# A change to a kernel

A Trainium2 kernel in raw Bass. Each change is traced through the code before it is run; then its result is given, and at the end why.

## The inputs

From the reference program:

~~~python
kernel_name = 'mk_decoder_postln_d1_seqx_r8_9a57c4'
~~~

The reference program's inputs, by name, type and shape:

~~~text
x: float32 [2, 256, 512]
ctx_4096: float32 [2, 512, 512]
L0_attn_ln_w: float32 [512]
L0_attn_ln_b: float32 [512]
L0_attn_Wq: float32 [512, 512]
L0_attn_Wk: float32 [128, 512]
L0_attn_Wv: float32 [128, 512]
L0_attn_Wo: float32 [512, 512]
L0_xattn_x1_scale: float32 [1]
L0_xattn_x1_zp: float32 [1]
L0_xattn_x2_scale: float32 [1]
L0_xattn_x2_zp: float32 [1]
L0_ffn_gate_qweight: int32 [64, 1376]
L0_ffn_gate_scales: float32 [4, 1376]
L0_ffn_gate_qzeros: int32 [4, 172]
L0_ffn_gate_g_idx: int32 [512]
L0_ffn_up_qweight: int32 [64, 1376]
L0_ffn_up_scales: float32 [4, 1376]
L0_ffn_up_qzeros: int32 [4, 172]
L0_ffn_up_g_idx: int32 [512]
L0_ffn_down_qweight: int32 [172, 512]
L0_ffn_down_scales: float32 [10, 512]
L0_ffn_down_qzeros: int32 [10, 64]
L0_ffn_down_g_idx: int32 [1376]
~~~

## The kernel

This version passes the check below. Parts that the changes do not touch are left out, as marked.

~~~python
from contextlib import ExitStack
import concourse.bass as bass
from concourse import mybir
F32, BF16, FP16, I32 = mybir.dt.float32, mybir.dt.bfloat16, mybir.dt.float16, mybir.dt.int32
ALU, ACT, AX = mybir.AluOpType, mybir.ActivationFunctionType, mybir.AxisListType
P = 128
B, S, D = 2, 256, 512
TILES = B * S // P
TPB = S // P
DC = D // P
HEADS, KV, DH = 32, 8, 16
REP = HEADS // KV
QKC = (HEADS + KV) * DH // P
WQ, WK, WV = 0, HEADS * DH, (HEADS + KV) * DH
WALL = (HEADS + 2 * KV) * DH
HALF = P // 2
QKW = P + HALF
SET = 8
SETS = HEADS // SET
PAIRS = SET // 2
KROWS = 4 * DH + 2
INTER = 1376
FC = -(-INTER // P)
GU, GD = D // P, INTER // P
MAGIC = 12582912.0
QB = 127.0
LN_EPS = 1e-5
ACT_MIN = 1e-5
PIECES = [(0, 512), (512, 512), (1024, INTER - 1024)]
def fwidth(j):
    return min(P, INTER - j * P)
def down_rows(j):
    if j < 8:
        return j, 8
    if j < 10:
        return 1024 + (j - 8), 2
    return 1280, 1
def gather_units():
    return [("gu", (m, c, p)) for p in range(len(PIECES)) for m in (1, 0) for c in range(DC)] + \
           [("down", j) for j in range(FC)]
def post_steps(b):
    return [(k, b) for k in ("attn_max", "attn_round", "attn_T", "attn_proj", "attn_ln", "ln_round", "ln_T",
                             "ctx_mm", "ctx_ln", "x2_T")]
SLOTS = B * SETS * PAIRS
MAX_LEAD = 8
SPLIT_END_AT = 4
CTX_REST_AT = 12
GU_SLOTS = 16
POST_FIRST, POST_END = 2, 8
DOWN_FIRST = 4
FFN_FIRST, FFN_EARLY = 8, 8
FILL = (1, 1, 0, 2, 1, 1, 1, 1, 1, 2)
DOWN_EARLY = 1
DOWN_CUTS = [(0, 4), (4, 8), (8, FC)]
def spread(steps, first, last):
    return [(first + n * (last - first) // len(steps), step) for n, step in enumerate(steps)]
def make_plan():
    ctx = [("ctx_op", (b, part, k)) for b in range(B) for part in range(2) for k in range(4)]
    plan = [("const", 0), ("wsum", 0), ("ln1_stats", 0), ("ln1", 0), ("xqT", 0), ("xqT", 1), ("ln1_stats", 1),
            ("wscale", 0), ("ln1", 1)] + ctx[:3] + [("xqT", 2)] + ctx[3:4] + [("xqT", 3)] + ctx[4:10] + \
           [("weights", 0), ("rowscale", 0), ("rowscale", 1), ("indices", 0)]
    ctx = ctx[10:]
    between = [("v", t) for t in range(TILES)] + [("onehots", n) for n in range(3)]
    for b in range(B):
        for c in (QKC - 1, *range(QKC - 1)):
            plan += [("qk", (b, c))] + between[:1]
            between = between[1:]
            if (b, c) in ((1, QKC - 4), (1, QKC - 3), (1, QKC - 2)):
                plan += [("scale_power", c - (QKC - 4))] + ctx[:1]
                ctx = ctx[1:]
    plan += [("qk_end", 0)]
    plan += [("split", 0)] + ctx[:2] + [("ints", 0)]
    ctx = ctx[2:]
    maxima = [("max", (s, q, pair)) for s in range(B * SETS) for q in range(TPB) for pair in range(PAIRS)]
    def max_steps(first, last):
        out = []
        for kind, (s, q, pair) in maxima[first:last]:
            out.append((kind, (s, q, pair)))
            if (q, pair) == (0, 0) and s >= 1:
                out.append(("maxT", s - 1))
            if pair == PAIRS - 1:
                out.append(("max_end", (s, q)))
        if first < len(maxima) <= last:
            out.append(("maxT", B * SETS - 1))
        return out
    extra = {z: [] for z in range(SLOTS + 1)}
    gather = gather_units()
    gu, down = gather[:6 * 4], gather[6 * 4:]
    half = SLOTS // B
    for z, step in spread(gu, 0, GU_SLOTS) + spread(post_steps(0), half + POST_FIRST, half + POST_END) + \
            spread(down, max(GU_SLOTS, half + DOWN_FIRST), SLOTS):
        extra[z].append(step)
    ffn = [("ffn", (0, j)) for j in range(FC)]
    for z, step in spread(ffn[:FFN_EARLY], half + FFN_FIRST, SLOTS):
        extra[z].append(step)
    ffn = ffn[FFN_EARLY:]
    lead = max_steps(0, 2 * MAX_LEAD)
    for n, step in enumerate(lead):
        plan += [step]
        if n == SPLIT_END_AT:
            plan += [("split_end", 0)]
        elif n == CTX_REST_AT:
            plan += ctx
    for z in range(SLOTS):
        ms = max_steps(2 * (z + MAX_LEAD), 2 * (z + MAX_LEAD) + 2)
        st, e, values = [("st", (z // 2, z % 2))], [x for x in extra[z] if x[0] != "ffn"], []
        if z % 2 == 0 and z >= 2:
            values += [("pv", z // 2 - 1)]
# ... lines 109 to 119 left out
    fill = ffn[:]
    for u in range(TPB):
        fill += [("down_mm", (0, u, c)) for c in range(3)] + [("down_out", (0, u))]
    for n, step in enumerate(post):
        plan += [step] + fill[:FILL[n]]
        fill = fill[FILL[n]:]
# ... lines 126 to 133 left out
    for step in plan:
        if step[0] in ("gu", "down"):
            out += late + [("pre", step)]
            late = [step]
        elif step[0] in ("max", "norm", "attn_max", "attn_proj", "ctx_mm"):
            out += [step] + late
            late = []
        elif step[0] in ("st", "ffn", "down_mm"):
# ... lines 142 to 146 left out
def decoder_layer(nc, x, ctx, wT, woT, ln_w, ln_b, qscal, gidx, sc_all, zq_all, qg, qu, qd, cst, shifts, out):
    plan = make_plan()
    with ExitStack() as stack:
        def sb(name, shape, dt):
            return stack.enter_context(nc.sbuf_tensor(name, shape, dt))
        def sem(name):
            return stack.enter_context(nc.semaphore(name))
# ... lines 154 to 157 left out
        region_a = sb("region_a", [P, FC * 2 * S], F32)
        w_raw = region_a[:, 0:DC * WALL].rearrange("p (c n) -> p c n", c=DC)
# ... lines 160 to 168 left out
                           for n in range(2))
        wo_q = sb("wo_q", [P, DC, D], BF16)
        qk_stack = sb("qk_stack", [P, B, HEADS + KV, S], FP16)
        w_f32 = region_a[:, FC * 2 * S - 2 * D - 128:FC * 2 * S - 128].rearrange("p (a n) -> p a n", a=2)
        w_down = [region_a[:, FC * S + j * D:FC * S + (j + 1) * D] for j in range(DOWN_EARLY)] + \
                 [qk_stack[:, :, :, :].rearrange("p b h t -> p (b h t)")[:, 2 * j * D:2 * (j + 1) * D].bitcast(F32)
                  for j in range(FC - DOWN_EARLY)]
        probs = sb("probs", [P, 2, PAIRS * 2 * S], F32)
# ... lines 177 to 213 left out
        row_s = sb("row_s", [P, TILES, 4], F32)
# ... lines 215 to 221 left out
        ones = probs_flat[:, 2 * D - P:2 * D]
        diag = probs_flat[:, 0:TILES * P].rearrange("p (u t) -> p u t", u=TILES)
        w_abs = probs_flat[:, DC * D:2 * DC * D].rearrange("p (c n) -> p c n", c=DC)
        def w_halves(m, c, piece):
            n0, nn = PIECES[piece]
            both = w_gu[:, m, c, n0:n0 + nn].bitcast(FP16)
            return both[:, 0:nn], both[:, nn:2 * nn]
        def tmp16(u):
            return tmp[:, u, 0, 0:D // 2].bitcast(BF16)
# ... lines 231 to 234 left out
        inv_n = small[:, 4:8]
        wsum = small[:, 8:12]
        wmean = small[:, 12:16]
        wscale = small[:, 16:20]
# ... lines 239 to 248 left out
        st_bank = stack.enter_context(nc.psum_tensor("st_bank", [P, 4, 512], F32))
        dve_bank = [stack.enter_context(nc.psum_tensor(f"dve_bank{i}", [P, 512], F32)) for i in range(2)]
        pv_bank = stack.enter_context(nc.psum_tensor("pv_bank", [P, 512], F32))
        act_bank = stack.enter_context(nc.psum_tensor("act_bank", [P, 512], F32))
        in_x, in_w, in_wo = [sem(f"in_x{b}") for b in range(B)], sem("in_w"), sem("in_wo")
# ... lines 254 to 259 left out
        bank_full, bank_free = sem("bank_full"), sem("bank_free")
        abank_full, abank_done = sem("abank_full"), sem("abank_done")
        wsum_ready, wscale_ready, w_scaled = sem("wsum_ready"), sem("wscale_ready"), sem("w_scaled")
        w_ready = sem("w_ready")
        const_ready = sem("const_ready")
        var_ready, rstd_ready = sem("var_ready"), sem("rstd_ready")
        norm_ready, scaled_ready = sem("norm_ready"), sem("scaled_ready")
        diag_ready, vscale_ready = sem("diag_ready"), sem("vscale_ready")
        rowq_ready = sem("rowq_ready")
        halves_ready = sem("halves_ready")
        scratch_ready = [[sem(f"scratch_ready{b}_{g}") for g in range(3)] for b in range(B)]
# ... lines 271 to 290 left out
        scratch = nc.dram_tensor("qk_scratch", [B, QKC, 2, P, S], FP16, kind="Internal").ap()
        units = gather_units()
        qk_steps = [i for kind, i in plan if kind == "qk"]
        st_items, n = {}, 0
        for kind, i in plan:
# ... lines 296 to 299 left out
        for kind, i in plan:
            if kind == "ffn":
                ffn_items[i] = n
            if kind in ("wscale", "rowscale", "qk", "ctx_sum", "max", "norm", "ffn") or \
                    (kind == "scale_power" and i >= 1) or (kind == "down_mm" and i[0] > 0 and i[2] == 0):
                n += 1
            if kind in ("attn_proj", "ctx_mm"):
                n += TPB
        def wait_taken(eng, item):
            eng.wait_ge(pair_free[item % 2], item // 2 + 1)
        def wait_exp(eng, n, part):
            wait_taken(eng, st_items["st", (n, part)])
        block = stack.enter_context(nc.Block())
        taken = {}
        n = 0
        for kind, i in plan:
# ... lines 316 to 319 left out
        def unit_size(unit):
            kind, i = unit
            return (P, PIECES[i[2]][1]) if kind == "gu" else (fwidth(i), D)
        class Ring:
            def __init__(self, slots):
                self.n, self.slots = 0, slots
            def fill(self, eng, free):
                if self.n >= self.slots:
                    eng.wait_ge(free, self.n - self.slots + 1)
                self.n += 1
                return (self.n - 1) % self.slots
            def take(self, eng, full):
                self.n += 1
                eng.wait_ge(full, self.n)
                return (self.n - 1) % self.slots
        class Pairs:
            def __init__(self):
                self.n = 0
            def fill(self, pe):
                if self.n >= 2:
                    pe.wait_ge(pair_free[self.n % 2], self.n // 2)
                self.n += 1
                return (self.n - 1) % 2
            def take(self, eng=None):
                self.n += 1
                if eng is not None:
                    eng.wait_ge(pair_full, self.n)
                return (self.n - 1) % 2
        @block.sync
        def _(sp):
            xt = x.rearrange("b (u p) d -> p (b u) d", p=P)
            sp.dma_start(state[:, 0:TPB, :], xt[:, 0:TPB, :]).then_inc(in_x[0], 16)
            sp.dma_start(gb[:, 0, :], ln_w.partition_broadcast(P)).then_inc(in_gb, 16)
            sp.dma_start(gb[:, 1, :], ln_b.partition_broadcast(P)).then_inc(in_gb, 16)
            sp.dma_start(ident[:, :], cst[:, 0:P]).then_inc(in_cst, 16)
            sp.dma_start(w_raw, wT).then_inc(in_w, 16)
            sp.dma_start(state[:, TPB:, :], xt[:, TPB:, :]).then_inc(in_x[1], 16)
            sp.dma_start(wo_raw, woT).then_inc(in_wo, 16)
            sp.dma_start(scal[:, :], qscal).then_inc(in_s, 16)
# ... lines 359 to 364 left out
            for kind, i in plan:
                if kind == "qk":
# ... lines 367 to 381 left out
                    if c == QKC - 2:
                        sp.wait_ge(scratch_ready[b][2], 16 * (QKC - 2))
                        for r, dst in rows:
                            sp.dma_start(dst[:, SET:HEADS, :].rearrange("d (c j) t -> d c (j t)", j=SET),
                                         scratch[b, 1:QKC - 1, r // 2].rearrange("c (d j) t -> d c (j t)", d=DH)).then_inc(stack_ready[b][1], 16)
                if kind == "weights":
                    for b in range(B):
                        sp.dma_start(ctx_raw[:, b, :, :], ctx[:, b, :, :]).then_inc(in_ctx[b], 16)
                if kind == "rowscale" and i == B - 1:
                    sp.wait_ge(w_ready, 2)
                    sp.dma_start(s_f32[0:96, :], sc_all).then_inc(in_sc, 16)
                    sp.dma_start(packed[0], qg).then_inc(in_q, 16)
                    sp.dma_start(packed[1], qu).then_inc(in_q, 16)
                    sp.dma_start(packed_down[:, :, :], qd).then_inc(in_qd, 16)
                if kind == "maxT":
                    s = i
                    sp.wait_ge(abank_done, taken["maxT", s, s])
                    b, h0 = s // SETS, SET * (s % SETS)
                    for a in range(2):
# ... lines 401 to 410 left out
        def _(pe):
            ring, aring, pairs = Ring(2), Ring(1), Pairs()
            rows = [0]
            def transpose_rows(k, t=None):
                if t is None:
                    rows[0] += 1
                    pe.wait_ge(rowq_ready, rows[0])
                else:
                    pe.wait_ge(x1_cast, t + 1)
                aring.fill(pe, abank_done)
                dst = act_bank[:, 0:D // 2].bitcast(BF16)
                src = tmp16(k)
                for c in range(DC):
                    last = pe.transpose(dst[:, c * P:(c + 1) * P], src[:, c * P:(c + 1) * P], ident16[:, :])
                last.then_inc(abank_full, 1)
            for kind, i in plan:
                if kind == "wscale":
                    pe.wait_ge(wsum_ready, 4)
                    k = ring.fill(pe, bank_free)
                    pe.matmul(dve_bank[k][:, 0:4], ones[:, :], wsum, start=True, stop=True).then_inc(bank_full, 1)
                if kind == "xqT":
                    if i == 0:
                        pe.wait_ge(const_ready, 1)
                    transpose_rows(i % TPB)
                if kind == "rowscale":
                    b = i
                    pe.wait_ge(diag_ready, b + 1)
                    k = ring.fill(pe, bank_free)
                    for u in range(TPB):
                        last = pe.matmul(dve_bank[k][:, u * P:(u + 1) * P], ones[:, :], diag[:, TPB * b + u, :], start=True, stop=True)
                    last.then_inc(bank_full, 1)
                if kind == "qk":
                    b, c = i
# ... lines 444 to 538 left out
                if kind == "pv":
                    n = i
                    s, kc = n // TPB, n % TPB
                    b, g0 = s // SETS, (SET * (s % SETS)) // REP
                    if n == 0:
                        pe.wait_ge(abank_done, taken["v", TILES - 1, TILES - 1])
                    if kc == 0 and s >= 1:
                        pe.wait_ge(oT_ready, s)
                    wait_exp(pe, n, 0)
# ... lines 548 to 638 left out
        def _(act):
            aring, pairs = Ring(1), Pairs()
            rows_scaled = [0]
            def scale_rows(src):
                for u in range(TPB):
                    rows_scaled[0] += 1
                    act.wait_ge(norm_ready, rows_scaled[0])
                    act.activation(tmp[:, u, 1, :], src(u), ACT.Copy, scale=amax[:, u, 2:3]).then_inc(scaled_ready, 1)
            def evacuate_rows(t):
                aring.take(act, abank_full)
                act.activation(rowT[:, :, t * P:(t + 1) * P],
                               act_bank[:, 0:D // 2].bitcast(BF16).rearrange("p (c t) -> p c t", c=DC),
                               ACT.Copy).then_inc(abank_done, 1)
            def cast(n):
                kk, nn = unit_size(units[n])
                act.wait_ge(unpacked, n + 1)
                if n >= 2:
                    wait_taken(act, st_items[units[n - 2]])
                act.activation(nib16[0:kk, n % 2, 0:nn], nibbles[0:kk, n % 2, 0:nn], ACT.Copy).then_inc(nib_ready, 1)
            for j in range(SET):
                act.dma_start(trig[j::SET, :, :].rearrange("d a t -> d (a t)"), cst[0:DH, P:P + 2 * S]).then_inc(in_trig, 16)
            for kind, i in plan:
                if kind == "wsum":
                    act.wait_ge(in_w, 16)
                    for n, (a, e) in enumerate(((WQ, WK), (WK, WV), (WV, WALL))):
                        act.activation(w_abs[:, :, 0:e - a], w_raw[:, :, a:e], ACT.Abs,
                                       accum_out=wsum[:, n:n + 1]).then_inc(wsum_ready, 1)
                        act.wait_ge(wsum_ready, n + 1)
                    act.wait_ge(in_wo, 16)
                    act.activation(w_abs[:, :, :], wo_raw, ACT.Abs, accum_out=wsum[:, 3:4]).then_inc(wsum_ready, 1)
                if kind == "wscale":
                    act.wait_ge(wscale_ready, 1)
                    turned = w_turn.rearrange("p (k c d j) -> p k c j d", k=DC, c=QKC, j=SET)
                    raw = w_raw[:, :, 0:WV].rearrange("p k (c j d) -> p k c j d", c=QKC, j=SET)
                    for kc in range(DC):
                        act.activation(turned[:, kc, 0:QKC - 1, :, :], raw[:, kc, 0:QKC - 1, :, :], ACT.Copy, scale=wscale[:, 0:1])
                    act.activation(turned[:, :, QKC - 1, :, :], raw[:, :, QKC - 1, :, :], ACT.Copy, scale=wscale[:, 1:2])
                    act.activation(w_raw[:, :, WV:WALL], w_raw[:, :, WV:WALL], ACT.Copy, scale=wscale[:, 2:3]).then_inc(w_scaled, 1)
                    act.activation(wo_raw, wo_raw, ACT.Copy, scale=wscale[:, 3:4]).then_inc(w_scaled, 1)
                if kind == "xqT":
                    evacuate_rows(i)
                if kind == "qk":
# ... lines 681 to 684 left out
                if kind == "v":
                    aring.take(act, abank_full)
                    act.wait_ge(vscale_ready, i // TPB + 1)
                    act.wait_ge(v_cleared, 1)
                    act.activation(v_rows[:, i, :, 0:DH], act_bank[:, 0:P].rearrange("p (g d) -> p g d", g=KV),
                                   ACT.Copy, scale=row_s[:, i, 1:2]).then_inc(abank_done, 1)
                if kind == "ctx_op":
                    b, part, k = i
                    raw, quantised = (m[:, b, 2 * part:2 * part + 2, :] for m in (ctx_raw, ctx_q))
                    if k == 0:
                        act.wait_ge(in_ctx[b], 16)
                        act.wait_ge(const_ready, 2)
                    else:
                        act.wait_ge(ctx_step, 3 * (2 * b + part) + k)
                    if k == 0:
# ... lines 700 to 794 left out
        def _(pool):
            n = 0
            steps = [0]
            def done(ins):
                steps[0] += 1
                ins.then_inc(pool_step, 1)
                pool.wait_ge(pool_step, steps[0])
            done(pool.memset(v_rows[:, :, :, :], 0.0))
            pool.memset(v_rows[:, :, :, DH:DH + 1], 1.0).then_inc(v_cleared, 1)
            pool.wait_ge(v_cleared, 1)
            pool.memset(qk_stack[4 * DH:KROWS, :, HEADS:, :], -1.0).then_inc(rows_cleared, 1)
            pool.wait_ge(rows_cleared, 1)
            pool.wait_ge(const_ready, 1)
            for kind, i in plan:
                if kind in ("ln1_stats", "attn_proj", "ctx_mm", "down_out"):
                    for t in [TPB * i[0] + i[1]] if kind == "down_out" else range(TPB * i, TPB * i + TPB):
                        n += 1
                        pool.wait_ge(var_ready, n)
                        pool.tensor_tensor(rstd[:, t:t + 1], mv[:, t, 2:3], half_neg, ALU.pow).then_inc(rstd_ready, 1)
                        pool.wait_ge(rstd_ready, n)
                if kind == "pre" and units.index(i) >= 1 and units[units.index(i) - 1][0] == "gu":
                    k = units.index(i) - 1
                    high, low = w_halves(*units[k][1])
                    pool.wait_ge(high_w, k + 1)
                    pool.tensor_tensor(low, w_f32[:, k % 2, 0:unit_size(units[k])[1]], high, ALU.subtract).then_inc(low_w, 1)
                    pool.wait_ge(low_w, k + 1)
                if kind == "indices":
                    pool.wait_ge(in_s, 80)
                    f = gixf
                    done(pool.tensor_copy(f[:, 0, :], gix[:, :]))
                    gu_cols, d_cols = slice(0, 2 * DC), slice(2 * DC, 19)
                    for cols, g in ((gu_cols, GU), (d_cols, GD)):
                        done(pool.tensor_scalar(f[:, 1, cols], f[:, 0, cols], 0.0, float(g), ALU.is_lt, ALU.mult))
                    done(pool.tensor_tensor(f[:, 2, :], f[:, 0, :], f[:, 1, :], ALU.add))
                    for cols, g in ((gu_cols, GU), (d_cols, GD)):
                        done(pool.tensor_scalar(f[:, 0, cols], f[:, 2, cols], 0.0, float(g - 1), ALU.max, ALU.min))
                    for k in range(19):
                        done(pool.tensor_scalar(onehotT[:, k, :], rowcode[:, 0 if k < DC else 1 if k < 2 * DC else 2, :],
                                                f[:, 0, k:k + 1], None, ALU.is_equal))
                    pool.sem_inc(onehotT_ready, 1)
                    done(pool.memset(s_rows[96:P, :].bitcast(F32), 0.0))
                    done(pool.memset(z_rows[0:96, :].bitcast(F32), 0.0))
                if kind == "split":
                    pool.wait_ge(s_split, 2)
                    pool.tensor_tensor(s_rest[0:96, :], s_f32[0:96, :], s_part[0:96, :], ALU.subtract).then_inc(s_rest_ready, 1)
                    pool.wait_ge(s_rest_ready, 1)
                if kind == "ints":
                    pool.wait_ge(z_ints_ready, 1)
                    z = z_int[96:P, :, :]
                    for dst, src in ((z_rows[96:P, 0:1024].rearrange("p (v i) -> p v i", v=8), z[:, :, 0:128]),
                                     (z_rows[96:P, 1024:1280].rearrange("p (c i r) -> p r c i", c=2, r=4),
                                      z[:, :, 128:160].rearrange("p (r c) i -> p r c i", c=2)),
                                     (z_rows[96:P, 1280:INTER].rearrange("p (i v) -> p v i", v=8), z[:, :, 160:172])):
                        done(pool.tensor_scalar(dst, src, -1.0, -1.0, ALU.mult, ALU.add))
                    pool.sem_inc(z_ready, 1)
                if kind == "split_end":
                    pool.wait_ge(s_split, 4)
                    pool.tensor_tensor(s_rows[64:96, :], s_rest[64:96, :], s_part[64:96, :], ALU.subtract).then_inc(srows_ready, 1)
                    pool.wait_ge(srows_ready, 1)
        @block.vector
        def _(dve):
            ring = Ring(2)
            steps, lns, scaled = [0], [0], [0]
            def link(*instructions):
                for ins in instructions:
                    steps[0] += 1
                    ins.then_inc(dve_step, 1)
                dve.wait_ge(dve_step, steps[0])
            def statistics(tiles):
                link(*[dve.bn_stats(stats[:, t, 0:6], state[:, t, :]) for t in tiles])
                link(*[dve.bn_aggr(mv[:, t, 0:2], stats[:, t, 0:6]) for t in tiles])
                for t in tiles:
                    dve.tensor_scalar(mv[:, t, 2:3], mv[:, t, 1:2], LN_EPS, None, ALU.add).then_inc(var_ready, 1)
                lns[0] += len(tiles)
            def normalise(tiles):
                dve.wait_ge(rstd_ready, lns[0])
                link(*[dve.tensor_scalar(state[:, t, :], state[:, t, :], mv[:, t, 0:1], rstd[:, t:t + 1],
                                         ALU.subtract, ALU.mult) for t in tiles])
            def unpack(n):
                kind, i = units[n]
                kk, nn = unit_size(units[n])
                if kind == "gu":
                    m, c, piece = i
                    n0 = PIECES[piece][0]
                    src, amount = packed[m][:, n0:n0 + nn], shift[:, c:c + 1]
                else:
                    part = 0 if i < 8 else 1 if i < 10 else 2
                    if i == 0:
                        dve.wait_ge(in_qd, 16)
                    src, amount = packed_down[0:kk, part, :], shift[0:kk, DC + i:DC + i + 1]
                dve.tensor_scalar(nibbles[0:kk, n % 2, 0:nn], src, amount, 15, ALU.logical_shift_right,
                                  ALU.bitwise_and).then_inc(unpacked, 1)
            def quantise_rows(tiles, src):
                link(*[dve.tensor_reduce(amax[:, u, 0:1], src(u), AX.X, ALU.max, apply_absolute_value=True) for u in range(TPB)])
                link(*[dve.tensor_scalar(row_s[:, t, 0:1], amax[:, u, 0:1], ACT_MIN, 1.0 / QB, ALU.max, ALU.mult)
                       for u, t in enumerate(tiles)])
            for kind, i in plan:
                if kind == "const":
                    link(dve.memset(magic, MAGIC), dve.memset(half_neg, -0.5), dve.memset(top, MAGIC + 255.0),
                         dve.memset(unmagic, -(MAGIC + 128.0)), dve.memset(mid, 127.0),
                         dve.memset(ones[:, :], 1.0), dve.memset(ones16[:, :], 1.0),
                         dve.memset(inv_n[:, 0:1], 1.0 / (HEADS * DH * D)), dve.memset(inv_n[:, 1:3], 1.0 / (KV * DH * D)),
                         dve.memset(inv_n[:, 3:4], 1.0 / (D * D)))
                    dve.wait_ge(in_cst, 16)
                    link(dve.tensor_copy(ident16[:, :], ident[:, :]), dve.tensor_copy(identh[:, :], ident[:, :]))
                    dve.sem_inc(const_ready, 1)
                if kind == "wscale":
                    k = ring.take(dve, bank_full)
                    link(dve.tensor_tensor(wmean, dve_bank[k][:, 0:4], inv_n, ALU.mult))
                    dve.tensor_scalar(wmean, wmean, 1e-5, None, ALU.max).then_inc(bank_free, 1)
                    dve.wait_ge(bank_free, 1)
                    dve.reciprocal(wscale, wmean).then_inc(wscale_ready, 1)
                    link(dve.tensor_scalar(k_fold, wmean[:, 1:2], float(DH) ** -0.5, None, ALU.mult))
                    dve.wait_ge(in_s, 80)
                    link(dve.reciprocal(inv_s[:, 0:1], scal[:, 0:1]), dve.reciprocal(inv_s[:, 1:2], scal[:, 2:3]),
                         dve.tensor_scalar(off1, scal[:, 1:2], -1.0, 128.0, ALU.mult, ALU.add),
                         dve.tensor_scalar(off2, scal[:, 3:4], -1.0, 128.0, ALU.mult, ALU.add),
                         dve.tensor_tensor(ss, scal[:, 0:1], scal[:, 2:3], ALU.mult))
                    link(dve.tensor_tensor(ss_off1, ss, off1, ALU.mult), dve.tensor_tensor(ss_off2, ss, off2, ALU.mult))
                    dve.scalar_tensor_tensor(out=ss_off12, in0=ss_off1, scalar=float(D), in1=off2,
                                             op0=ALU.mult, op1=ALU.mult).then_inc(const_ready, 1)
                if kind == "weights":
                    for b in range(B):
                        link(*[dve.tensor_tensor(row_s[:, t, 1:2], row_s[:, t, 0:1], wmean[:, 2:3], ALU.mult)
                               for t in range(TPB * b, TPB * b + TPB)])
                        dve.sem_inc(vscale_ready, 1)
                    dve.wait_ge(w_scaled, 1)
                    qk, raw_v = w_qk[:, :, 0:P], w_raw[:, :, WV:WALL]
                    link(dve.tensor_scalar(qk, w_turn.rearrange("p (k n) -> p k n", n=P), MAGIC, MAGIC, ALU.add, ALU.subtract),
                         dve.tensor_scalar(w_v, raw_v, MAGIC, MAGIC, ALU.add, ALU.subtract))
                    link(dve.tensor_scalar(qk, qk, 1.0, -1.0, ALU.min, ALU.max), dve.tensor_scalar(w_v, w_v, 1.0, -1.0, ALU.min, ALU.max))
                    link(dve.tensor_copy(w_qk[:, :, P:QKW], w_qk[:, :, 0:HALF]))
                    dve.sem_inc(w_ready, 1)
                    dve.wait_ge(w_scaled, 2)
                    link(dve.tensor_scalar(wo_q[:, :, :], wo_raw, MAGIC, MAGIC, ALU.add, ALU.subtract))
                    dve.tensor_scalar(wo_q[:, :, :], wo_q[:, :, :], 1.0, -1.0, ALU.min, ALU.max).then_inc(w_ready, 1)
                if kind == "ln1_stats":
                    dve.wait_ge(in_x[i], 16)
                    statistics(range(TPB * i, TPB * i + TPB))
                if kind == "ln1":
                    b = i
                    tiles = range(TPB * b, TPB * b + TPB)
                    dve.wait_ge(in_gb, 32)
                    if b >= 1:
                        dve.wait_ge(abank_done, taken["xqT", TPB * b - 1, TPB * b - 1])
                    link(*[dve.scalar_tensor_tensor(out=tmp[:, u, 1, :], in0=state[:, t, :], scalar=mv[:, t, 0:1],
                                                    in1=gb[:, 0, :], op0=ALU.subtract, op1=ALU.mult)
                           for u, t in enumerate(tiles)])
                    dve.wait_ge(rstd_ready, lns[0])
                    link(*[dve.scalar_tensor_tensor(out=tmp[:, u, 0, :], in0=tmp[:, u, 1, :], scalar=rstd[:, t:t + 1],
                                                    in1=gb[:, 1, :], op0=ALU.mult, op1=ALU.add) for u, t in enumerate(tiles)])
                    quantise_rows(tiles, lambda u: tmp[:, u, 0, :])
                    for u, t in enumerate(tiles):
                        link(dve.reciprocal(amax[:, u, 2:3], row_s[:, t, 0:1]))
                    link(*[dve.tensor_scalar(tmp[:, u, 1, :], tmp[:, u, 0, :], amax[:, u, 2:3], None, ALU.mult) for u in range(TPB)])
                    for u in range(TPB):
                        dve.tensor_scalar(tmp16(u), tmp[:, u, 1, :], MAGIC, MAGIC, ALU.add, ALU.subtract).then_inc(rowq_ready, 1)
                    link(*[dve.tensor_scalar(diag[:, t, :], ident[:, :], row_s[:, t, 0:1], None, ALU.mult)
                           for u, t in enumerate(tiles)])
                    dve.sem_inc(diag_ready, 1)
                if kind == "rowscale":
                    b = i
                    k = ring.take(dve, bank_full)
                    dve.wait_ge(in_trig, 16 * SET)
                    link(dve.tensor_tensor(trig_s[:, b, 0, :], trig[:, 0, :], dve_bank[k][:, 0:S], ALU.mult),
                         dve.tensor_tensor(trig_s[:, b, 1, :], trig[:, 1, :], dve_bank[k][:, 0:S], ALU.mult))
                    dve.sem_inc(bank_free, 1)
                if kind in ("qk", "qk_end"):
                    n = qk_steps.index(i) if kind == "qk" else len(qk_steps)
                    if kind == "qk":
                        b, c = i
                        k = ring.take(dve, bank_full)
                        fold = k_fold if c == QKC - 1 else wmean[:, 0:1]
                        rot = tmp[:, n % 2, 0, :]
                        dve.scalar_tensor_tensor(out=rot, in0=dve_bank[k][:, :], scalar=fold,
                                                 in1=trig_s[:, b, :, :].rearrange("p a t -> p (a t)"),
                                                 op0=ALU.mult, op1=ALU.mult).then_inc(bank_free, 1)
                    if n >= 1:
                        b, c = qk_steps[n - 1]
                        dve.wait_ge(high_ready, n)
                        dve.tensor_tensor(qk_halves[b][:, c, 1, :], tmp[:, (n - 1) % 2, 1, 0:S], qk_halves[b][:, c, 0, :],
                                          ALU.subtract).then_inc(halves_ready, 1)
                    if kind == "qk":
                        dve.wait_ge(bank_free, ring.n)
                        if n >= 2:
                            dve.wait_ge(halves_ready, n - 1)
                        dve.tensor_tensor(tmp[:, n % 2, 1, 0:S], rot[:, 0:S], rot[:, S:2 * S], ALU.add).then_inc(turned_ready, 1)
                if kind == "scale_power" and i == 0:
# ... lines 983 to 1002 left out
                if kind == "ctx_sum":
# ... lines 1004 to 1006 left out
                    k = ring.take(dve, bank_full)
                    dve.tensor_scalar(corr[:, b, :], dve_bank[k][:, :], ss_off1, ss_off12, ALU.mult, ALU.add).then_inc(bank_free, 1)
                if kind == "ints":
                    dve.wait_ge(in_sc, 32)
# ... lines 1011 to 1013 left out
                if kind == "split_end":
                    dve.wait_ge(in_q, 32)
                    unpack(0)
                    unpack(1)
                    for b in range(B):
                        for g, count in enumerate((1, 1, QKC - 2)):
                            dve.wait_ge(scratch_ready[b][g], 16 * count)
                    dve.wait_ge(abank_done, taken["onehots", 2, 2])
                if kind == "max":
                    s, q, pair = i
                    k = ring.take(dve, bank_full)
                    dve.tensor_reduce(mrow[:, q, 0, 2 * pair:2 * pair + 2],
                                      dve_bank[k][:, :].rearrange("p (e k) -> p e k", e=2), AX.X, ALU.max).then_inc(bank_free, 1)
                if kind == "max_end":
                    s, q = i
# ... lines 1029 to 1143 left out
def kernel(**inputs):
# ... lines 1145 to 1148 left out
    def pack(m):
        return np.ascontiguousarray(m.reshape(-1, P, m.shape[1]).transpose(1, 0, 2))
# ... lines 1151 to 1206 left out
    args = [nc.dram_tensor(n, v.shape, mybir.dt.from_np(v.dtype), kind="ExternalInput").ap() for n, v in arrays.items()]
    out = nc.dram_tensor("out", (B, S, D), F32, kind="ExternalOutput").ap()
# ... lines 1209 to 1212 left out
~~~

## The check

Each version is built for the chip and then run in the instruction-level simulator with its race detector on. The run must end, and the outputs must be finite and agree with the reference within bounds. A version can fail by a data race, a semaphore race, a deadlock, NaN or inf, wrong values, a read of memory that it has not written, or a refusal by the build. The simulator fills memory that was never written with NaN and refuses most reads of bytes that still belong to an earlier tile.

## Change 1, to the kernel above

~~~diff
--- before.py
+++ after.py
@@ -42,35 +42,27 @@
     return [(k, b) for k in ("attn_max", "attn_round", "attn_T", "attn_proj", "attn_ln", "ln_round", "ln_T",
                              "ctx_mm", "ctx_ln", "x2_T")]
 SLOTS = B * SETS * PAIRS
-MAX_LEAD = 8
-SPLIT_END_AT = 4
-CTX_REST_AT = 12
 GU_SLOTS = 16
-POST_FIRST, POST_END = 2, 8
-DOWN_FIRST = 4
-FFN_FIRST, FFN_EARLY = 8, 8
-FILL = (1, 1, 0, 2, 1, 1, 1, 1, 1, 2)
 DOWN_EARLY = 1
 DOWN_CUTS = [(0, 4), (4, 8), (8, FC)]
+LEAD = 6
+QK_SPAN = (0, 6)
+GU_SPANS = ((2, 14), (14, 20), (20, 24))
+DOWN_SPAN = (24, 32)
+POST_SPAN = (18, 26)
+FFN_SPAN = (25, 32)
+FFN_EARLY = 8
+FILL = (1, 1, 0, 2, 1, 1, 1, 1, 1, 2)
+CTX_SPAN = (0, 8)
+SPLIT_AT = 0
 def spread(steps, first, last):
     return [(first + n * (last - first) // len(steps), step) for n, step in enumerate(steps)]
 def make_plan():
     ctx = [("ctx_op", (b, part, k)) for b in range(B) for part in range(2) for k in range(4)]
-    plan = [("const", 0), ("wsum", 0), ("ln1_stats", 0), ("ln1", 0), ("xqT", 0), ("xqT", 1), ("ln1_stats", 1),
-            ("wscale", 0), ("ln1", 1)] + ctx[:3] + [("xqT", 2)] + ctx[3:4] + [("xqT", 3)] + ctx[4:10] + \
-           [("weights", 0), ("rowscale", 0), ("rowscale", 1), ("indices", 0)]
-    ctx = ctx[10:]
-    between = [("v", t) for t in range(TILES)] + [("onehots", n) for n in range(3)]
-    for b in range(B):
-        for c in (QKC - 1, *range(QKC - 1)):
-            plan += [("qk", (b, c))] + between[:1]
-            between = between[1:]
-            if (b, c) in ((1, QKC - 4), (1, QKC - 3), (1, QKC - 2)):
-                plan += [("scale_power", c - (QKC - 4))] + ctx[:1]
-                ctx = ctx[1:]
-    plan += [("qk_end", 0)]
-    plan += [("split", 0)] + ctx[:2] + [("ints", 0)]
-    ctx = ctx[2:]
+    plan = [("const", 0), ("ln1_stats", 0), ("idents", 0), ("wsum", 0), ("ln1", 0), ("wscale", 0), ("ln1_q", 0), ("xqT", 0), ("xqT", 1),
+            ("rowscale", 0), ("ln1_stats", 1), ("weights", 0), ("indices", 0), ("qk", (0, QKC - 1)), ("wo_sum", 0), ("qk", (0, 0)),
+            ("wo_scale", 0), ("v", 0), ("scalars", 0), ("qk", (0, 1)), ("v", 1), ("wo", 0), ("qk", (0, 2)), ("qk", (0, 3)), ("qk_end", 0),
+            ]
     maxima = [("max", (s, q, pair)) for s in range(B * SETS) for q in range(TPB) for pair in range(PAIRS)]
     def max_steps(first, last):
         out = []
@@ -83,26 +75,31 @@
         if first < len(maxima) <= last:
             out.append(("maxT", B * SETS - 1))
         return out
-    extra = {z: [] for z in range(SLOTS + 1)}
-    gather = gather_units()
-    gu, down = gather[:6 * 4], gather[6 * 4:]
-    half = SLOTS // B
-    for z, step in spread(gu, 0, GU_SLOTS) + spread(post_steps(0), half + POST_FIRST, half + POST_END) + \
-            spread(down, max(GU_SLOTS, half + DOWN_FIRST), SLOTS):
-        extra[z].append(step)
-    ffn = [("ffn", (0, j)) for j in range(FC)]
-    for z, step in spread(ffn[:FFN_EARLY], half + FFN_FIRST, SLOTS):
-        extra[z].append(step)
-    ffn = ffn[FFN_EARLY:]
-    lead = max_steps(0, 2 * MAX_LEAD)
+    ln1 = [("ln1", 1), ("ln1_q", 1), ("xqT", 2), ("xqT", 3), ("rowscale", 1)]
+    rest = [("scale_power", 0), ("onehots", 0), ("scale_power", 1), ("onehots", 1), ("scale_power", 2), ("onehots", 2), ("split", 0), ("ints", 0), ("v", 2), ("v", 3)]
+    lead = max_steps(0, 2 * LEAD)
+    plan += ln1 + rest[:8]
+    ctx_now = 4
     for n, step in enumerate(lead):
         plan += [step]
-        if n == SPLIT_END_AT:
-            plan += [("split_end", 0)]
-        elif n == CTX_REST_AT:
-            plan += ctx
+        if n < ctx_now:
+            plan += ctx[:1]
+            ctx = ctx[1:]
+    plan += [("split_end", 0)]
+    extra = {z: [] for z in range(SLOTS + 1)}
+    half = SLOTS // B
+    gather = gather_units()
+    steps = spread([("qk", (1, c)) for c in (QKC - 1, *range(QKC - 1))] + [("qk_end", 1)] + rest[8:], *QK_SPAN) + spread(ctx, *CTX_SPAN)
+    for p, span in enumerate(GU_SPANS):
+        steps += spread(gather[8 * p:8 * p + 8], *span)
+    steps += spread(gather[24:], *DOWN_SPAN) + spread(post_steps(0), *POST_SPAN)
+    ffn = [("ffn", (0, j)) for j in range(FC)]
+    steps += spread(ffn[:FFN_EARLY], *FFN_SPAN)
+    ffn = ffn[FFN_EARLY:]
+    for z, step in steps:
+        extra[z].append(step)
     for z in range(SLOTS):
-        ms = max_steps(2 * (z + MAX_LEAD), 2 * (z + MAX_LEAD) + 2)
+        ms = max_steps(2 * (z + LEAD), 2 * (z + LEAD) + 2)
         st, e, values = [("st", (z // 2, z % 2))], [x for x in extra[z] if x[0] != "ffn"], []
         if z % 2 == 0 and z >= 2:
             values += [("pv", z // 2 - 1)]
@@ -169,8 +166,8 @@
                            for n in range(2))
         wo_q = sb("wo_q", [P, DC, D], BF16)
         qk_stack = sb("qk_stack", [P, B, HEADS + KV, S], FP16)
-        w_f32 = region_a[:, FC * 2 * S - 2 * D - 128:FC * 2 * S - 128].rearrange("p (a n) -> p a n", a=2)
-        w_down = [region_a[:, FC * S + j * D:FC * S + (j + 1) * D] for j in range(DOWN_EARLY)] + \
+        w_f32 = region_a[:, FC * S:FC * S + 2 * D].rearrange("p (a n) -> p a n", a=2)
+        w_down = [region_a[:, FC * S + (j + 2) * D:FC * S + (j + 3) * D] for j in range(DOWN_EARLY)] + \
                  [qk_stack[:, :, :, :].rearrange("p b h t -> p (b h t)")[:, 2 * j * D:2 * (j + 1) * D].bitcast(F32)
                   for j in range(FC - DOWN_EARLY)]
         probs = sb("probs", [P, 2, PAIRS * 2 * S], F32)
@@ -300,7 +297,7 @@
         for kind, i in plan:
             if kind == "ffn":
                 ffn_items[i] = n
-            if kind in ("wscale", "rowscale", "qk", "ctx_sum", "max", "norm", "ffn") or \
+            if kind in ("wscale", "wo_scale", "rowscale", "qk", "ctx_sum", "max", "norm", "ffn") or \
                     (kind == "scale_power" and i >= 1) or (kind == "down_mm" and i[0] > 0 and i[2] == 0):
                 n += 1
             if kind in ("attn_proj", "ctx_mm"):
@@ -349,10 +346,10 @@
         def _(sp):
             xt = x.rearrange("b (u p) d -> p (b u) d", p=P)
             sp.dma_start(state[:, 0:TPB, :], xt[:, 0:TPB, :]).then_inc(in_x[0], 16)
+            sp.dma_start(w_raw, wT).then_inc(in_w, 16)
             sp.dma_start(gb[:, 0, :], ln_w.partition_broadcast(P)).then_inc(in_gb, 16)
             sp.dma_start(gb[:, 1, :], ln_b.partition_broadcast(P)).then_inc(in_gb, 16)
             sp.dma_start(ident[:, :], cst[:, 0:P]).then_inc(in_cst, 16)
-            sp.dma_start(w_raw, wT).then_inc(in_w, 16)
             sp.dma_start(state[:, TPB:, :], xt[:, TPB:, :]).then_inc(in_x[1], 16)
             sp.dma_start(wo_raw, woT).then_inc(in_wo, 16)
             sp.dma_start(scal[:, :], qscal).then_inc(in_s, 16)
@@ -387,7 +384,7 @@
                 if kind == "weights":
                     for b in range(B):
                         sp.dma_start(ctx_raw[:, b, :, :], ctx[:, b, :, :]).then_inc(in_ctx[b], 16)
-                if kind == "rowscale" and i == B - 1:
+                if kind == "wo":
                     sp.wait_ge(w_ready, 2)
                     sp.dma_start(s_f32[0:96, :], sc_all).then_inc(in_sc, 16)
                     sp.dma_start(packed[0], qg).then_inc(in_q, 16)
@@ -425,12 +422,17 @@
                 last.then_inc(abank_full, 1)
             for kind, i in plan:
                 if kind == "wscale":
+                    pe.wait_ge(wsum_ready, 3)
+                    pe.wait_ge(const_ready, 1)
+                    k = ring.fill(pe, bank_free)
+                    pe.matmul(dve_bank[k][:, 0:3], ones[:, :], wsum[:, 0:3], start=True, stop=True).then_inc(bank_full, 1)
+                if kind == "wo_scale":
                     pe.wait_ge(wsum_ready, 4)
                     k = ring.fill(pe, bank_free)
-                    pe.matmul(dve_bank[k][:, 0:4], ones[:, :], wsum, start=True, stop=True).then_inc(bank_full, 1)
+                    pe.matmul(dve_bank[k][:, 0:1], ones[:, :], wsum[:, 3:4], start=True, stop=True).then_inc(bank_full, 1)
                 if kind == "xqT":
                     if i == 0:
-                        pe.wait_ge(const_ready, 1)
+                        pe.wait_ge(const_ready, 2)
                     transpose_rows(i % TPB)
                 if kind == "rowscale":
                     b = i
@@ -664,6 +666,7 @@
                         act.activation(w_abs[:, :, 0:e - a], w_raw[:, :, a:e], ACT.Abs,
                                        accum_out=wsum[:, n:n + 1]).then_inc(wsum_ready, 1)
                         act.wait_ge(wsum_ready, n + 1)
+                if kind == "wo_sum":
                     act.wait_ge(in_wo, 16)
                     act.activation(w_abs[:, :, :], wo_raw, ACT.Abs, accum_out=wsum[:, 3:4]).then_inc(wsum_ready, 1)
                 if kind == "wscale":
@@ -674,6 +677,8 @@
                         act.activation(turned[:, kc, 0:QKC - 1, :, :], raw[:, kc, 0:QKC - 1, :, :], ACT.Copy, scale=wscale[:, 0:1])
                     act.activation(turned[:, :, QKC - 1, :, :], raw[:, :, QKC - 1, :, :], ACT.Copy, scale=wscale[:, 1:2])
                     act.activation(w_raw[:, :, WV:WALL], w_raw[:, :, WV:WALL], ACT.Copy, scale=wscale[:, 2:3]).then_inc(w_scaled, 1)
+                if kind == "wo_scale":
+                    act.wait_ge(wscale_ready, 2)
                     act.activation(wo_raw, wo_raw, ACT.Copy, scale=wscale[:, 3:4]).then_inc(w_scaled, 1)
                 if kind == "xqT":
                     evacuate_rows(i)
@@ -693,7 +698,7 @@
                     raw, quantised = (m[:, b, 2 * part:2 * part + 2, :] for m in (ctx_raw, ctx_q))
                     if k == 0:
                         act.wait_ge(in_ctx[b], 16)
-                        act.wait_ge(const_ready, 2)
+                        act.wait_ge(const_ready, 3)
                     else:
                         act.wait_ge(ctx_step, 3 * (2 * b + part) + k)
                     if k == 0:
@@ -888,6 +893,12 @@
                 link(*[dve.tensor_reduce(amax[:, u, 0:1], src(u), AX.X, ALU.max, apply_absolute_value=True) for u in range(TPB)])
                 link(*[dve.tensor_scalar(row_s[:, t, 0:1], amax[:, u, 0:1], ACT_MIN, 1.0 / QB, ALU.max, ALU.mult)
                        for u, t in enumerate(tiles)])
+            def mean_scale(a, e):
+                k = ring.take(dve, bank_full)
+                dve.tensor_tensor(wmean[:, a:e], dve_bank[k][:, 0:e - a], inv_n[:, a:e], ALU.mult).then_inc(bank_free, 1)
+                dve.wait_ge(bank_free, ring.n)
+                link(dve.tensor_scalar(wmean[:, a:e], wmean[:, a:e], 1e-5, None, ALU.max))
+                dve.reciprocal(wscale[:, a:e], wmean[:, a:e]).then_inc(wscale_ready, 1)
             for kind, i in plan:
                 if kind == "const":
                     link(dve.memset(magic, MAGIC), dve.memset(half_neg, -0.5), dve.memset(top, MAGIC + 255.0),
@@ -895,16 +906,17 @@
                          dve.memset(ones[:, :], 1.0), dve.memset(ones16[:, :], 1.0),
                          dve.memset(inv_n[:, 0:1], 1.0 / (HEADS * DH * D)), dve.memset(inv_n[:, 1:3], 1.0 / (KV * DH * D)),
                          dve.memset(inv_n[:, 3:4], 1.0 / (D * D)))
+                    dve.sem_inc(const_ready, 1)
+                if kind == "idents":
                     dve.wait_ge(in_cst, 16)
                     link(dve.tensor_copy(ident16[:, :], ident[:, :]), dve.tensor_copy(identh[:, :], ident[:, :]))
                     dve.sem_inc(const_ready, 1)
                 if kind == "wscale":
-                    k = ring.take(dve, bank_full)
-                    link(dve.tensor_tensor(wmean, dve_bank[k][:, 0:4], inv_n, ALU.mult))
-                    dve.tensor_scalar(wmean, wmean, 1e-5, None, ALU.max).then_inc(bank_free, 1)
-                    dve.wait_ge(bank_free, 1)
-                    dve.reciprocal(wscale, wmean).then_inc(wscale_ready, 1)
+                    mean_scale(0, 3)
                     link(dve.tensor_scalar(k_fold, wmean[:, 1:2], float(DH) ** -0.5, None, ALU.mult))
+                if kind == "wo_scale":
+                    mean_scale(3, 4)
+                if kind == "scalars":
                     dve.wait_ge(in_s, 80)
                     link(dve.reciprocal(inv_s[:, 0:1], scal[:, 0:1]), dve.reciprocal(inv_s[:, 1:2], scal[:, 2:3]),
                          dve.tensor_scalar(off1, scal[:, 1:2], -1.0, 128.0, ALU.mult, ALU.add),
@@ -914,10 +926,6 @@
                     dve.scalar_tensor_tensor(out=ss_off12, in0=ss_off1, scalar=float(D), in1=off2,
                                              op0=ALU.mult, op1=ALU.mult).then_inc(const_ready, 1)
                 if kind == "weights":
-                    for b in range(B):
-                        link(*[dve.tensor_tensor(row_s[:, t, 1:2], row_s[:, t, 0:1], wmean[:, 2:3], ALU.mult)
-                               for t in range(TPB * b, TPB * b + TPB)])
-                        dve.sem_inc(vscale_ready, 1)
                     dve.wait_ge(w_scaled, 1)
                     qk, raw_v = w_qk[:, :, 0:P], w_raw[:, :, WV:WALL]
                     link(dve.tensor_scalar(qk, w_turn.rearrange("p (k n) -> p k n", n=P), MAGIC, MAGIC, ALU.add, ALU.subtract),
@@ -925,6 +933,7 @@
                     link(dve.tensor_scalar(qk, qk, 1.0, -1.0, ALU.min, ALU.max), dve.tensor_scalar(w_v, w_v, 1.0, -1.0, ALU.min, ALU.max))
                     link(dve.tensor_copy(w_qk[:, :, P:QKW], w_qk[:, :, 0:HALF]))
                     dve.sem_inc(w_ready, 1)
+                if kind == "wo":
                     dve.wait_ge(w_scaled, 2)
                     link(dve.tensor_scalar(wo_q[:, :, :], wo_raw, MAGIC, MAGIC, ALU.add, ALU.subtract))
                     dve.tensor_scalar(wo_q[:, :, :], wo_q[:, :, :], 1.0, -1.0, ALU.min, ALU.max).then_inc(w_ready, 1)
@@ -937,6 +946,7 @@
                     dve.wait_ge(in_gb, 32)
                     if b >= 1:
                         dve.wait_ge(abank_done, taken["xqT", TPB * b - 1, TPB * b - 1])
+                        dve.wait_ge(halves_ready, QKC * b)
                     link(*[dve.scalar_tensor_tensor(out=tmp[:, u, 1, :], in0=state[:, t, :], scalar=mv[:, t, 0:1],
                                                     in1=gb[:, 0, :], op0=ALU.subtract, op1=ALU.mult)
                            for u, t in enumerate(tiles)])
@@ -946,6 +956,8 @@
                     quantise_rows(tiles, lambda u: tmp[:, u, 0, :])
                     for u, t in enumerate(tiles):
                         link(dve.reciprocal(amax[:, u, 2:3], row_s[:, t, 0:1]))
+                if kind == "ln1_q":
+                    tiles = range(TPB * i, TPB * i + TPB)
                     link(*[dve.tensor_scalar(tmp[:, u, 1, :], tmp[:, u, 0, :], amax[:, u, 2:3], None, ALU.mult) for u in range(TPB)])
                     for u in range(TPB):
                         dve.tensor_scalar(tmp16(u), tmp[:, u, 1, :], MAGIC, MAGIC, ALU.add, ALU.subtract).then_inc(rowq_ready, 1)
@@ -954,13 +966,16 @@
                     dve.sem_inc(diag_ready, 1)
                 if kind == "rowscale":
                     b = i
+                    link(*[dve.tensor_tensor(row_s[:, t, 1:2], row_s[:, t, 0:1], wmean[:, 2:3], ALU.mult)
+                           for t in range(TPB * b, TPB * b + TPB)])
+                    dve.sem_inc(vscale_ready, 1)
                     k = ring.take(dve, bank_full)
                     dve.wait_ge(in_trig, 16 * SET)
                     link(dve.tensor_tensor(trig_s[:, b, 0, :], trig[:, 0, :], dve_bank[k][:, 0:S], ALU.mult),
                          dve.tensor_tensor(trig_s[:, b, 1, :], trig[:, 1, :], dve_bank[k][:, 0:S], ALU.mult))
                     dve.sem_inc(bank_free, 1)
                 if kind in ("qk", "qk_end"):
-                    n = qk_steps.index(i) if kind == "qk" else len(qk_steps)
+                    n = qk_steps.index(i) if kind == "qk" else QKC * (i + 1)
                     if kind == "qk":
                         b, c = i
                         k = ring.take(dve, bank_full)
@@ -969,7 +984,7 @@
                         dve.scalar_tensor_tensor(out=rot, in0=dve_bank[k][:, :], scalar=fold,
                                                  in1=trig_s[:, b, :, :].rearrange("p a t -> p (a t)"),
                                                  op0=ALU.mult, op1=ALU.mult).then_inc(bank_free, 1)
-                    if n >= 1:
+                    if n >= 1 and (kind == "qk_end" or n % QKC > 0):
                         b, c = qk_steps[n - 1]
                         dve.wait_ge(high_ready, n)
                         dve.tensor_tensor(qk_halves[b][:, c, 1, :], tmp[:, (n - 1) % 2, 1, 0:S], qk_halves[b][:, c, 0, :],
@@ -1015,9 +1030,8 @@
                     dve.wait_ge(in_q, 32)
                     unpack(0)
                     unpack(1)
-                    for b in range(B):
-                        for g, count in enumerate((1, 1, QKC - 2)):
-                            dve.wait_ge(scratch_ready[b][g], 16 * count)
+                    for g, count in enumerate((1, 1, QKC - 2)):
+                        dve.wait_ge(scratch_ready[0][g], 16 * count)
                     dve.wait_ge(abank_done, taken["onehots", 2, 2])
                 if kind == "max":
                     s, q, pair = i
~~~

### Trace

1. The hunks, in order.
 - Constants: `MAX_LEAD`, `SPLIT_END_AT`, `CTX_REST_AT`, `POST_FIRST` and `DOWN_FIRST` go; `LEAD`, `QK_SPAN`, `GU_SPANS`, `DOWN_SPAN`, `POST_SPAN`, `FFN_SPAN` and `CTX_SPAN` come. `SPLIT_AT` has no printed use.
 - `make_plan` head: new steps `idents`, `ln1_q`, `wo_sum`, `wo_scale`, `scalars`, `wo`; only batch 0's qk steps precede `qk_end`.
 - `make_plan` body: batch 1's qk steps, `("qk_end", 1)`, `("v", 2)` and `("v", 3)` move into the slots.
 - `region_a`: `w_f32` goes to columns 2816:3840, `w_down[0]` to 3840:4352.
 - The bank count gains `wo_scale`.
 - SP: `w_raw` loads earlier; the quantised loads move to `wo`.
 - PE: `wscale` is split 3+1; the `xqT` wait becomes `const_ready` 2.
 - ACT: `wo_sum` and `wo_scale` are split off; the ctx wait becomes `const_ready` 3.
 - DVE: `mean_scale`, `idents`, `scalars`, `wo`, `ln1_q`; `vscale_ready` moves to `rowscale`; a `halves_ready` wait in `ln1`; the qk_end index; `split_end` drops batch 1's scratch waits.

2. `const_ready`. DVE raises it in `const` (1), `idents` (2) and `scalars` (3). Pool waits for 1 and reads `half_neg`, set in `const`. PE's `wscale` waits for 1 for `ones`; `xqT` waits for 2 for `ident16`. ACT's ctx_op with k == 0 waits for 3, for `scal`-derived values. The first ctx_op is in the lead, after `scalars`. The printed counts agree.

3. Weight scale. ACT's `wsum` makes three increments; PE `wscale` waits `pe.wait_ge(wsum_ready, 3)`. `mean_scale(0, 3)` takes bank 0 and waits `bank_free` at `ring.n` = 1, which its own product raises. `wo_sum` raises `wsum_ready` to 4, and PE `wo_scale` waits for 4. Takes on the DVE side: wscale 1, rowscale 2, qk 3, qk 4, wo_scale 5; PE fills in the same order. ACT `wo_scale` waits `wscale_ready` 2, raised by `mean_scale(3, 4)`; DVE `wo` then waits `w_scaled` 2. Could this be a cycle? PE's `wo_scale` needs only ACT's earlier `wo_sum`, so each wait points backwards in the plan.

4. New operands. `dve_bank[k][:, 0:e - a]` is the one PSUM input of its VectorE product, and `wmean[:, a:e]` is SBUF. `wsum[:, 3:4]` is written by ACT's `accum_out` before the matmul reads it. Both forms match operands used before, narrowed by columns, and PE output stays in PSUM fp32.

5. The qk pipeline. QKC = 40 * 16 / 128 = 5. `("qk_end", 0)` has n = 5 and finishes halves 5. In batch 1 the first step has n = 5; 5 % 5 == 0, so no halves step is repeated, and its `halves_ready` wait is for 4. `("qk_end", 1)` has n = 10 and finishes the tenth. `ln1` for b = 1 waits `halves_ready` 5 before overwriting `tmp`; `qk_end` 0 precedes it. Ten qk steps, ten increments.

6. `region_a`. FC * S = 11 * 256 = 2816, so `w_f32` is 2816:3840; `w_raw` ends at 4 * 768 = 3072. The raw V weights in columns 2816:3072 are last read in `weights`, long before slot 2's gather. The other views are in lines left out, so overlap there is undecided. Dropping the batch 1 scratch waits fits a move of `w_f32` away from what batch 1 still uses, though the printed lines do not prove it.

7. Slot placement. The list given to QK_SPAN (0, 6) has eight steps: five qk, `("qk_end", 1)`, `("v", 2)`, `("v", 3)`. `first + n * 6 // 8` gives 0, 0, 1, 2, 3, 3, 4, 5. Hence `("v", 2)` is in slot 4 and `("v", 3)` in slot 5. Batch 1's maxima start at index 32, and `2 * (z + 6) = 32` gives z = 10, after its qk steps, so that consumer is late enough.

8. Is V ready for its consumer? The plan still says `if z % 2 == 0 and z >= 2:` `values += [("pv", z // 2 - 1)]`, so `("pv", 0)` belongs to slot 2, `("pv", 1)` to slot 4. PE at the first of them executes:
 `if n == 0: pe.wait_ge(abank_done, taken["v", TILES - 1, TILES - 1])`, with TILES - 1 = 3.
 No hunk touches this line. In the former plan all four v steps stood among batch 0's and the first of batch 1's qk steps, before any slot.

9. What raises `abank_done` that far? The act_bank chain runs PE matmul, `abank_full`, ACT evacuation `.then_inc(abank_done, 1)`. ACT's v branch begins with `aring.take(act, abank_full)`, so `v(3)` needs PE to have issued the matmuls of `("v", 3)`. PE walks `plan` in one loop, so those follow `("pv", 0)` in its stream: slot 5 after slot 2.

10. Can other increments fill the count? The code filling `taken` is left out, but its use in `ln1` (`taken["xqT", ...]` before `tmp` is overwritten) and `maxT` (`taken["maxT", s, s]` before the maxima are copied out) shows it to be the cumulative number of evacuations through that step. Before slot 2 the plan has four xqT steps, v 0 and 1, three onehots, and early maxT steps; the number for `v(3)` includes these plus `v(2)` and itself. Later evacuations need later PE work as well. PE therefore waits at `pv(0)` for an increment that only its own later instruction can cause.

11. Could the left-out assembly lines (109 to 119) push `pv(0)` past slot 5? They are unseen, but `values` is created afresh in each trip of `for z in range(SLOTS)`, beside `st` and `e` of the same z. The printed tail moves only gather steps through `late`. Three slots' postponement has no sign in the printed code. The Trainium skill describes hangs of this kind as an unsatisfiable set of semaphore waits.

12. Remaining places. `split_end` waits for onehots 2, which is among `rest[:8]` before the lead. SP's `wo` waits `w_ready` 2, raised by DVE without needing SP beyond the initial loads. ctx_op moves to slots 0 to 7 next to gathers from slot 2; the `ctx_raw` allocation is left out, so a possible alias with `w_gu` stays open, and is at most a possible race.

13. Weighing. The circular wait at `pv(0)` holds on every schedule, as PE blocks in slot 2 on a v step it reaches in slot 5. A race in unseen aliases would be only a possibility. The forecast is a hang, with PE stopped at `abank_done` and the other engines starving behind it.

Verdict before the run: it deadlocks (chance of passing: 5 in 100).

### Result

The version deadlocked.

~~~text
DeadlockException: Deadlock detected!
simulate(): machine quiescent with 17 timeline(s) still parked — deadlock:
  core 0 I-117: parked on SemWait { wait: SyncWait { sync_type: semaphore, id: 134, ant_name: Some("halves_ready"), wait_mode: sem_ge_imm, wait_value: Some(9), wait_reg: None }, receive_overhead_ns: 0 }
  core 0 I-1888: parked on SemWait { wait: SyncWait { sync_type: semaphore, id: 115, ant_name: Some("pair_full"), wait_mode: sem_ge_imm, wait_value: Some(4), wait_reg: None }, receive_overhead_ns: 8 }
  core 0 I-2488: parked on SemWait { wait: SyncWait { sync_type: semaphore, id: 155, ant_name: Some("high_w"), wait_mode: sem_ge_imm, wait_value: Some(1), wait_reg: None }, receive_overhead_ns: 35 }
  core 0 I-2904: parked on SemWait { wait: SyncWait { sync_type: semaphore, id: 118, ant_name: Some("bank_full"), wait_mode: sem_ge_imm, wait_value: Some(34), wait_reg: None }, receive_overhead_ns: 7 }
[cut]
~~~

## Trying a fix

Steps 8 to 11 found it; the PE line is likely cut. `halves_ready` 9 needs `("qk", (1, 3))` in slot 3, beyond PE's stop at `pv(0)`. Batch 0 reads V tiles 0 and 1, so the repair waits per batch, keeping `("v", 2)` and `("v", 3)` late.

~~~diff
--- before.py
+++ after.py
@@ -543,6 +543,6 @@
                     s, kc = n // TPB, n % TPB
                     b, g0 = s // SETS, (SET * (s % SETS)) // REP
-                    if n == 0:
-                        pe.wait_ge(abank_done, taken["v", TILES - 1, TILES - 1])
+                    if kc == 0 and s % SETS == 0:
+                        pe.wait_ge(abank_done, taken["v", TPB * (b + 1) - 1, TPB * (b + 1) - 1])
                     if kc == 0 and s >= 1:
                         pe.wait_ge(oT_ready, s)
~~~

`("pv", 0)` now waits for the evacuation of `("v", 1)`, which precedes the slots, and `("pv", 8)` in slot 18 waits for `("v", 3)` from slot 5. Both waits point backwards in the plan, and the V tiles stay ordered. The first fault may have hidden others: the context operations now run beside the gather, and their buffers are declared in left-out lines. A pass is somewhat likelier than a failure. Chance of passing: 66 in 100.

The patched version deadlocked.

~~~text
DeadlockException: Deadlock detected!
simulate(): machine quiescent with 9 timeline(s) still parked — deadlock:
  Core 0: ACT waits for PE, PE waits for ACT.
  Core 0: ACT is stuck at I-2221 (Activation, kernel.py:797): bank_full (Sem118) is 89 and must be >= 90. PE I-985 (Matmult, kernel.py:615) would add 1, but comes 25 instructions after I-960, where PE is stuck; 32 more instructions would add to it.
  Core 0: PE is stuck at I-960 (EventSemaphore, just before kernel.py:615): abank_done (Sem121) is 22 and must be >= 25. ACT I-2234 (Activation, kernel.py:748) would add 1, but comes 8 instructions after I-2221, where ACT is stuck; 8 more instructions would add to it.
[cut]
~~~

### A second try, on top of the first

The run shows that the first fault is gone; a second, which it hid, now shows. PE needs `abank_done` 25 and has 22. Four xqT, four v, three onehots, seven maxT, two attn_T and two ln_T evacuations make 22; two of `("x2_T", 0)` and the last maxT likely make 25. `POST_SPAN = (18, 26)` puts x2_T at 18 + 9 * 8 // 10 = 25; `FFN_SPAN = (25, 32)` puts `("ffn", (0, 0))` in slot 25 too. There `values` excludes ffn steps, and left-out lines likely place them first, so PE waits for its own later transposes and ACT for `bank_full` 90. Formerly x2_T stood in slot 23, ffn from 24. The repair starts ffn one slot later, leaving the post steps alone.

~~~diff
--- before.py
+++ after.py
@@ -51,5 +51,5 @@
 DOWN_SPAN = (24, 32)
 POST_SPAN = (18, 26)
-FFN_SPAN = (25, 32)
+FFN_SPAN = (26, 32)
 FFN_EARLY = 8
 FILL = (1, 1, 0, 2, 1, 1, 1, 1, 1, 2)
~~~

The ffn steps fall in slots 26, 26, 27, 28, 29, 29, 30 and 31, all after `("x2_T", 0)` and the last maxT in slot 25, so PE has issued the transposes before it waits for count 25. The counts come from the plan and move with it. Two ffn steps in a slot stood there already. The tail for batch 1 is untested, so a pass is likely but not sure. Chance of passing: 70 in 100.

The patched version passed the check.

The run confirms that both waits are now met; the patched version was not run on a chip. The patch cures both faults; the first five `ffn` steps stand one slot later than in change 1, two of them leaving slot 25. The first patched run tested the V wait alone; the later start of `ffn` was not run without it. That `ffn` steps precede x2_T within a slot was a guess at left-out lines, which the second message supports; PE's wait on `abank_done` at the `ffn` step stands in left-out lines too. The second try misnames a list: it is `e` that leaves the `ffn` steps out, while `values` starts empty.

## Why change 1 failed

The rule comes from the code: an in-order stream must not wait for a count that cannot be reached without its own later work. Before the change, all four v steps preceded every slot, so a wait for the last tile at the first `pv` step cost no order. Once batch 1's V moves into the slots, that one wait is too wide, and each batch has to wait for its own last tile.

The second fault breaks the same rule through two spans that meet. Where the awaited count needs the waiting engine's own work in the producer step, as it needs PE's here, a consumer spread into its producer's own slot is safe only if the assembly of the slot puts the producer first; a later slot is safe on either reading. The former constants kept the two in separate slots.

A chip would hang too (not run); the Trainium skill's hang page lists an unsatisfiable set of semaphore waits as a cause.

The trace in hindsight. Steps 7 to 9 decided the first deadlock. The trace missed the second: step 12 did not compare `POST_SPAN` with `FFN_SPAN`.

One side remark in step 8 is false: "all four v steps stood among batch 0's and the first of batch 1's qk steps". QKC is 5, and the former `between` list put the four v steps after batch 0's first four qk steps, none in batch 1. Step 6 is also wrong on one point: of columns 2816:3072 only 2944:3072 hold raw V weights (WV is 640, and the last chunk starts at 2304), while 2816:2944 hold K weights, last read by ACT in `wscale`; both reads still come long before slot 2. Step 12's "ctx_op moves to slots 0 to 7" holds for twelve of the sixteen; four stand in the lead. Step 3's "needs only ACT's earlier `wo_sum`" leaves out the `bank_free` wait in `ring.fill`, here for 3, which the earlier `("qk", (0, QKC - 1))` raises. Step 10's "early maxT steps" before slot 2 are one step, `("maxT", 0)`.

Steps 10 and 11 leaned on left-out lines (`taken`, slot assembly); the runs support both readings. The alias doubts of steps 6 and 12 lie in lines that the patch leaves alone, and the patched version passed the check.

To carry over. When a plan moves producer steps later in one engine's stream, look up each wait on one of them (`taken[...]` here) and check that its consumer step still stands after that producer in the same stream, also where two spans put both into one slot.
